# A change to a kernel

A Trainium2 kernel in raw Bass. Each change is traced through the code before it is run; then its result is given, and at the end why.

## The inputs

From the reference program:

~~~python
kernel_name = 'mk_gnn_preln_d2_gnn_r8_71c7cb'
~~~

The reference program's inputs, by name, type and shape:

~~~text
x: float32 [1024, 512]
src: int32 [16384]
dst: int32 [16384]
L0_gnn_Wq: float32 [512, 512]
L0_gnn_bq: float32 [512]
L0_gnn_Wk: float32 [512, 512]
L0_gnn_bk: float32 [512]
L0_gnn_Wv: float32 [512, 512]
L0_gnn_bv: float32 [512]
L1_gnn_W1: float32 [512, 512]
L1_gnn_b1: float32 [512]
L1_gnn_gamma: float32 [512]
L1_gnn_beta: float32 [512]
L1_gnn_W2: float32 [512, 512]
L1_gnn_b2: float32 [512]
~~~

## The kernel

This version passes the check below. Parts that the changes do not touch are left out, as marked.

~~~python
from contextlib import ExitStack
import concourse.bass as bass
from concourse import mybir
P = 128
N = 1024
D = 512
E = 16384
NT = N // P
KC = D // P
NCH = E // P
HALF = 512
UNROLL = 4
RING = 4
BLOCKS = (7, 0, 1, 2, 3, 4, 5, 6)
QUOTAS = (3, 2, 2, 2, 2, 2, 2, 1)
TURNS = ((0, 1, 2, 3), (4, 5), (6, 7))
KV_BANKS = 3
LOADS = 2
XT = 4
EXACT = 4096.0
SCALE = float(D) ** -0.5
NEG = -1.0e6
EPS = 1e-5
ALU = mybir.AluOpType
ACT = mybir.ActivationFunctionType
AX = mybir.AxisListType
# ... lines 27 to 33 left out
def gnn_kernel(nc, x, src, dst, Wq, bq, Wk, bk, Wv, bv, W1, b1, gamma, beta, W2, b2, out):
    ctx = ExitStack()
    def sb(name, shape, dt, where=ctx):
        return where.enter_context(nc.sbuf_tensor(name, shape, dt))
    def shared(*groups):
        made = []
        for g in groups:
            s = ExitStack()
            made += [sb(name, shape, dt, s) for name, shape, dt in g]
            s.close()
        return made
    def hold(name, kib):
        sb(name, [P, 256 * kib], F32)
# ... lines 47 to 58 left out
    qh, src_oh, edge_i, edge_f = shared(
        [("qh", [P, NT, 2, KC * P], F32R)],
        [("src_oh", [P, RING, UNROLL, N], BF16)],
        [("edge_i", [P, 2, P], I32), ("edge_f", [P, 2, P], F32)])
# ... lines 63 to 67 left out
    T = sb("T", [P, 2, N], F32)
    cnt16 = sb("cnt16", [P, NT, N], I16)
    adj = sb("adj", [P, NT, N], U8)
    xt = sb("xt", [P, XT, D], F32)
# ... lines 72 to 79 left out
    vb = sb("vb", [P, 2, D], F32)
    bias_row = sb("bias_row", [P, 2, D], F32)
    ident = sb("ident", [P, P], F32)
    identb = sb("identb", [P, P], BF16)
    zerob = sb("zerob", [P, P], BF16)
    ones = sb("ones", [P, P], F32)
    half_pow = sb("half_pow", [P, NT], F32)
# ... lines 87 to 95 left out
    lsum = sb("lsum", [P, 4, NT], F32)
    lnc = sb("lnc", [P, 6, NT], F32)
    deg = sb("deg", [P, NT], F32)
    dinv = sb("dinv", [P, NT], F32)
# ... lines 100 to 102 left out
    bnst = sb("bnst", [P, 2, 6], F32)
    bnag = sb("bnag", [P, NT, 2], F32)
    bnc = sb("bnc", [P, 4, KC], F32)
    lnb = sb("lnb", [P, 4, NT], F32)
    ps = ctx.enter_context(nc.psum_tensor("ps", [P, 8, HALF], F32))
    bank = lambda b: ps[:, b, :]
    sem_names = """ident_ready iota_ready consts item_raw item_biased item_hi item_lo cnt_act cnt_dve edges_in x_in0 x_in1 x_in2 x_in3 wA_in0 wA_in1 wB_in0 wB_in1 w2_in0 w2_in1 w_hi w_lo bcol_in bias_in b1_in
    edge_f_ready ecol_ps ecol_ready span_ready span_max bounds_ready onehots onehots_used c_done c16
    adjT_ready adj_ps adj_evac  dinv_ready ln_sum ln_mean ln_sq ln_coef h_ready hT_ps hT_hi hT_lo
    kv_ps q_ps q_hi q_lo s_ps mask_set masked top_ready exp_done rinv_ready pT_ps p_hi p_lo
    pv_ps x1_ready bn_ready ln2_coef h2_ready h2T_ps h2T_hi h2T_lo w1_ps h1_tmp h1_hi h1_lo
    diag_ready bc_ps bc_ready cnt_ready agg1_ps g_ready gstat z_coef z_ready z_hi z_lo w2_ps h2b_tmp h2b_hi h2b_lo
    agg2_ps out_ready out_done0 out_done1 out_done2 out_done3 small pool_small flag_max flag_ready res_ready res_used vb_small""".split()
    S = {n: ctx.enter_context(nc.semaphore(n)) for n in sem_names}
    kv = [("k", n, c) if what == "k" else ("v", KC * n + c, 0) for n in range(2) for what in "kv" for c in range(KC)]
    behind = [kv[sum(QUOTAS[:i]):sum(QUOTAS[:i + 1])] for i in range(NT)]
    kv_bank = lambda item: 5 + kv.index(item) % KV_BANKS
    EARLY = len(TURNS[0])
    items = []
    for i in range(NT):
        items += [("h", t, 0) for t in (TURNS[i] if 0 < i < len(TURNS) else ())] + behind[i]
    nth = lambda item: items.index(item) + 1
    turn_bank = lambda t: (2, 3, 5, 6)[t] if t < EARLY else 2 + t % 2
    q_bank = lambda g: 4 + g if g < KC else 6 + g % 2
    adj_bank = lambda i: 4 - i % 2
    def item_dest(item, part):
        what, n, c = item
        if what == "h":
            return hT[:, part, :, n * P:(n + 1) * P]
        return kT[:, part, c, n * HALF:(n + 1) * HALF] if what == "k" else v[:, n, part, :]
    weights = [(Wk, wA, wA_raw, "wA_in", 16), (Wv, wB, wB_raw, "wB_in", 16), (Wq, wA, wA_raw, "wA_in", 32),
               (W1, wB, wB_raw, "wB_in", 32), (W2, w2, w2_raw, "w2_in", 16)]
    def weight_load(i, j, what):
        k = KC // LOADS
        w, raw = weights[i][1:3]
        at, part = {"hi": (w, 0), "lo": (w, 1), "raw": (raw, 1)}[what]
        return at[:, part, j * k:(j + 1) * k, :]
    ACT_COUNTS, DVE_COUNTS = (0, 1, 2, 3), (4, 5, 6, 7)
    SPLIT_Q = next(i for i in range(NT) if kv[-KC - 1] in behind[i])
    block = ctx.enter_context(nc.Block())
    @block.sync
    def _(sp):
        sp.dma_start(edge_i[:, 0, :], dst.rearrange("(c j) -> c j", j=P)).then_inc(S["edges_in"], 16)
        sp.dma_start(edge_i[:, 1, :], src.rearrange("(c j) -> c j", j=P)).then_inc(S["edges_in"], 16)
        def load_x(n):
            if XT <= n < NT + XT:
                sp.wait_ge(S["h_ready"], n - XT + 1)
            if n >= NT + XT:
                sp.wait_ge(S["x1_ready"], n - NT - XT + 1)
            sp.dma_start(xt[:, n % XT, :], x[(n % NT) * P:(n % NT + 1) * P, :]).then_inc(S[f"x_in{n % XT}"], 16)
        def load_w(i):
            k = KC // LOADS
            for j in range(LOADS):
                sp.dma_start(weight_load(i, j, "raw"), weights[i][0].rearrange("(k p) n -> p k n", p=P)[
                    :, j * k:(j + 1) * k, :]).then_inc(S[f"{weights[i][3]}{j}"], 16)
# ... lines 158 to 183 left out
        for u in range(XT):
            sp.wait_ge(S[f"out_done{u}"], 16 * NT // XT)
    @block.gpsimd
    def _(pool):
        def pw(out_, in_, w):
            return pool.tensor_tensor(out_, in_, half_pow[:, 0:w], ALU.pow)
        pool.memset(ident[:, :], 0.0).then_inc(S["small"], 1)
        pool.iota(blk0[:, :], pattern=[[P, NT]], base=0, channel_multiplier=0,
                  allow_small_or_imprecise_dtypes=True)
        pool.iota(chunk1[:, 0:1], pattern=[[0, 1]], base=1, channel_multiplier=1,
                  allow_small_or_imprecise_dtypes=True)
        pool.iota(chunk1[:, 1:2], pattern=[[0, 1]], base=NCH, channel_multiplier=-1,
                  allow_small_or_imprecise_dtypes=True).then_inc(S["iota_ready"], 1)
        pool.wait_ge(S["small"], 1)
        pool.affine_select(out=ident[:, :], in_=ident[:, :], compare_op=ALU.not_equal, fill=1.0, base=0,
                           pattern=[[-1, P]], channel_multiplier=1).then_inc(S["ident_ready"], 1)
        pool.iota(iota[:, :], pattern=[[1, N]], base=0, channel_multiplier=0,
                  allow_small_or_imprecise_dtypes=True).then_inc(S["iota_ready"], 1)
        pool.memset(zerob[:, :], 0.0)
        pool.memset(half_pow[:, :], -0.5).then_inc(S["consts"], 1)
        pool.wait_ge(S["span_ready"], 1)
        pool.partition_all_reduce(spanr[:, :, :].rearrange("p a b -> p (a b)"),
                                  span[:, :, :].rearrange("p a b -> p (a b)"), P,
                                  bass.bass_isa.ReduceOp.max).then_inc(S["span_max"], 1)
        pool.wait_ge(S["ident_ready"], 1)
        pool.tensor_copy(identb[:, :], ident[:, :])
        pool.memset(ones[:, :], 1.0).then_inc(S["consts"], 1)
        n_small = [0]
        def step(ins):
            n_small[0] += 1
            ins.then_inc(S["pool_small"], 1)
            pool.wait_ge(S["pool_small"], n_small[0])
        def ln1_mean(t):
            pool.wait_ge(S["ln_sum"], t + 1)
            pool.tensor_scalar(lnc[:, 0, t:t + 1], lsum[:, 0, t:t + 1], -1.0 / D, 0.0, ALU.mult,
                               ALU.add).then_inc(S["ln_mean"], 1)
        def ln1_coef(t):
            pool.wait_ge(S["ln_sq"], t + 1)
            step(pool.tensor_scalar(lnc[:, 1, t:t + 1], lsum[:, 1, t:t + 1], 1.0 / D, EPS, ALU.mult, ALU.add))
            step(pw(lnc[:, 2, t:t + 1], lnc[:, 1, t:t + 1], 1))
            pool.tensor_tensor(lnc[:, 3, t:t + 1], lnc[:, 0, t:t + 1], lnc[:, 2, t:t + 1],
                               ALU.mult).then_inc(S["ln_coef"], 1)
        def split_w(i):
            for j in range(LOADS):
                pool.wait_ge(S["w_hi"], i * LOADS + j + 1)
                pool.tensor_tensor(weight_load(i, j, "lo"), weight_load(i, j, "raw"), weight_load(i, j, "hi").bitcast(F32),
                                   ALU.subtract).then_inc(S["w_lo"], 1)
        def split_item(item):
            i = nth(item)
            buf = vb[:, i % 2, :]
            if item[0] == "v":
                pool.wait_ge(S["item_raw"], i)
                pool.tensor_tensor(buf, buf, bias_row[:, 0, :], ALU.add).then_inc(S["item_biased"], 1)
            pool.wait_ge(S["item_hi"], i)
            if item[0] == "h":
                buf = buf.rearrange("p (k n) -> p k n", k=KC)
            pool.tensor_tensor(item_dest(item, 1), buf, item_dest(item, 0).bitcast(F32),
                               ALU.subtract).then_inc(S["item_lo"], 1)
        for t in TURNS[0]:
            ln1_mean(t)
            ln1_coef(t)
        split_w(0)
        split_w(1)
        pool.wait_ge(S["bias_in"], 16)
        for i in range(NT):
            if 0 < i < len(TURNS):
                for t in TURNS[i]:
                    split_item(("h", t, 0))
            if i + 1 < len(TURNS):
                for t in TURNS[i + 1]:
                    ln1_mean(t)
                    ln1_coef(t)
            for item in behind[i]:
                split_item(item)
            if i == SPLIT_Q:
                split_w(2)
        pool.wait_ge(S["flag_max"], 1)
        pw(dinv[:, :], deg[:, :], NT).then_inc(S["dinv_ready"], 1)
        pool.partition_all_reduce(degm[:, 2:3], degm[:, 1:2], P,
                                  bass.bass_isa.ReduceOp.max).then_inc(S["flag_max"], 1)
        def mask_fill(t):
            if t >= 2:
                pool.wait_ge(S["pT_ps"], t - 1)
            pool.memset(T[:, t % 2, :], NEG / SCALE).then_inc(S["mask_set"], 1)
        def ln2_coef(t):
            pool.wait_ge(S["bn_ready"], t + 1)
            step(pool.tensor_scalar(lnb[:, 0, t:t + 1], bnag[:, t, 1:2], 1.0, EPS, ALU.mult, ALU.add))
            step(pw(lnb[:, 1, t:t + 1], lnb[:, 0, t:t + 1], 1))
            step(pool.tensor_scalar(lnb[:, 2, t:t + 1], bnag[:, t, 0:1], -1.0, 0.0, ALU.mult, ALU.add))
            pool.tensor_tensor(lnb[:, 3, t:t + 1], lnb[:, 2, t:t + 1], lnb[:, 1, t:t + 1],
                               ALU.mult).then_inc(S["ln2_coef"], 1)
        mask_fill(0)
        mask_fill(1)
        split_w(3)
        for t in range(NT):
            ln2_coef(t)
# ... lines 280 to 294 left out
    def _(act):
        def split_w(i):
            for j in range(LOADS):
                act.wait_ge(S[f"{weights[i][3]}{j}"], weights[i][4])
                act.activation(weight_load(i, j, "hi"), weight_load(i, j, "raw"),
                               ACT.Copy).then_inc(S["w_hi"], 1)
        def hT_hi(t):
            act.wait_ge(S["hT_ps"], t + 1)
            act.activation(hT[:, 0, :, t * P:(t + 1) * P], bank(turn_bank(t)).rearrange("p (k n) -> p k n", k=KC),
                           ACT.Copy).then_inc(S["hT_hi"], 1)
        def adj_out(i):
            act.wait_ge(S["adj_ps"], i + 1)
            act.activation(adj[:, :, BLOCKS[i] * P:(BLOCKS[i] + 1) * P],
                           bank(adj_bank(i)).bitcast(BF16).rearrange("p (s n) -> p s n", s=NT),
                           ACT.Copy).then_inc(S["adj_evac"], 1)
        def layer_norm(t):
            h = T[:, (t % KC) // 2, (t % 2) * D:(t % 2 + 1) * D]
            act.wait_ge(S[f"x_in{t % XT}"], 16 * (t // XT + 1))
            if t >= KC:
                act.wait_ge(S["hT_ps"], t - KC + 1)
            act.activation(h, xt[:, t % XT, :], ACT.Copy, accum_out=lsum[:, 0, t:t + 1]).then_inc(S["ln_sum"], 1)
            act.wait_ge(S["ln_mean"], t + 1)
            act.activation(h, xt[:, t % XT, :], ACT.Square, bias=lnc[:, 0, t:t + 1],
                           accum_out=lsum[:, 1, t:t + 1]).then_inc(S["ln_sq"], 1)
            act.wait_ge(S["ln_coef"], t + 1)
            act.activation(h, xt[:, t % XT, :], ACT.Relu, bias=lnc[:, 3, t:t + 1],
                           scale=lnc[:, 2, t:t + 1]).then_inc(S["h_ready"], 1)
        def counts(i):
            b = BLOCKS[i]
            act.wait_ge(S["c_done"], i + 1)
            act.activation(cnt16[:, b, :], ps[:, 0:2, :].rearrange("p a n -> p (a n)"), ACT.Copy,
                           accum_out=deg[:, b:b + 1]).then_inc(S["c16"], 1)
        def hi_of(item):
            i = nth(item)
            act.wait_ge(*((S["item_biased"], item[1] + 1) if item[0] == "v" else (S["item_raw"], i)))
            buf = vb[:, i % 2, :]
            if item[0] == "h":
                buf = buf.rearrange("p (k n) -> p k n", k=KC)
            act.activation(item_dest(item, 0), buf, ACT.Copy).then_inc(S["item_hi"], 1)
        late = []
        def take(item):
# ... lines 336 to 338 left out
            if i > 2:
                act.wait_ge(S["item_lo"], i - 2)
            if what == "k":
                ins = act.activation(vb[:, i % 2, :], bank(kv_bank(item)), ACT.Identity, bias=bcol[:, 1, c:c + 1])
            else:
                ins = act.activation(vb[:, i % 2, :], bank(turn_bank(n) if what == "h" else kv_bank(item)), ACT.Copy)
            ins.then_inc(S["item_raw"], 1)
            while late:
                hi_of(late.pop())
            if what == "v":
                late.append(item)
            else:
                hi_of(item)
        for t in TURNS[0]:
            layer_norm(t)
        split_w(0)
        act.wait_ge(S["bcol_in"], 64)
        for i in range(NT):
            if i < len(TURNS):
                for t in TURNS[i]:
                    hT_hi(t) if t < EARLY else take(("h", t, 0))
            counts(i)
            if i == 0:
                split_w(1)
            if i + 1 < len(TURNS):
                for t in TURNS[i + 1]:
                    layer_norm(t)
            if i >= 2:
                adj_out(i - 2)
            for item in behind[i]:
                take(item)
            while late:
                hi_of(late.pop())
# ... lines 372 to 374 left out
        adj_out(NT - 1)
        def q_hi(g):
            n, c = divmod(g, KC)
            act.wait_ge(S["q_ps"], g + 1)
            act.activation(qh[:, 4 * n:4 * n + 4, 0, c * P:(c + 1) * P], bank(q_bank(g)), ACT.Identity,
                           bias=bcol[:, 0, c:c + 1]).then_inc(S["q_hi"], 1)
        for g in range(KC):
            q_hi(g)
        def softmax_exp(t):
            act.wait_ge(S["top_ready"], t + 1)
            act.activation(T[:, t % 2, :], T[:, t % 2, :], ACT.Exp, bias=smx[:, 1, t:t + 1], scale=SCALE,
                           accum_out=smx[:, 2, t:t + 1]).then_inc(S["exp_done"], 1)
        def p_hi(t):
            act.wait_ge(S["pT_ps"], t + 1)
            if t >= 2:
                act.wait_ge(S["pv_ps"], t - 1)
            act.activation(pT[:, t % 2, 0, :, :], ps[:, 4:6, :].rearrange("p a (k n) -> p (a k) n", n=P),
                           ACT.Copy).then_inc(S["p_hi"], 1)
        def h2_relu(t):
            act.wait_ge(S["ln2_coef"], t + 1)
            if t >= 1:
                act.wait_ge(S["h2T_ps"], t)
            act.activation(ht[:, :], x1[:, t, :], ACT.Relu, bias=lnb[:, 3, t:t + 1],
                           scale=lnb[:, 1, t:t + 1]).then_inc(S["h2_ready"], 1)
        def h2T_hi(t):
            act.wait_ge(S["h2T_ps"], t + 1)
            if t >= 1:
                act.wait_ge(S["w1_ps"], t)
            act.activation(hnT[:, 0, :], bank(7), ACT.Copy).then_inc(S["h2T_hi"], 1)
        def h1_hi(t):
            act.wait_ge(S["h1_tmp"], t + 1)
            act.activation(qh[:, t, 0, :], vb[:, t % 2, :], ACT.Copy, scale=dinv[:, t:t + 1]).then_inc(S["h1_hi"], 1)
        def count_parts(blocks):
            for b in blocks:
                act.activation(cnt[:, b, :], cnt16[:, b, :], ACT.Copy).then_inc(S["cnt_act"], 1)
        act.wait_ge(S["dinv_ready"], 1)
        for i in range(NT + 2):
# ... lines 412 to 414 left out
            if i == 1:
                q_hi(KC + 2)
                q_hi(KC + 3)
            if 1 <= i <= NT:
                p_hi(i - 1)
            if i == 0:
                q_hi(KC)
                q_hi(KC + 1)
            if i < NT:
                softmax_exp(i)
            if i == 0:
                split_w(3)
            if i == 3:
                split_w(4)
            if i >= 2:
                h1_hi(i - 2)
            if i == NT - 1:
                act.wait_ge(S["s_ps"], NT)
                count_parts(ACT_COUNTS)
        act.wait_ge(S["bc_ps"], 1)
        act.activation(T[:, 1, :], ps[:, 4:6, :].rearrange("p a n -> p (a n)"), ACT.Copy).then_inc(S["bc_ready"], 1)
        for c in range(KC):
            act.wait_ge(S["z_coef"], c + 1)
            act.activation(g32[:, c, :], g32[:, c, :], ACT.Relu, bias=bnc[:, 3, c:c + 1],
                           scale=bnc[:, 2, c:c + 1]).then_inc(S["z_ready"], 1)
            act.wait_ge(S["z_ready"], c + 1)
            act.activation(zT[:, 0, c, :], g32[:, c, :], ACT.Copy).then_inc(S["z_hi"], 1)
        for t in range(NT):
            act.wait_ge(S["h2b_tmp"], t + 1)
            act.activation(qh[:, t, 0, :], vb[:, t % 2, :], ACT.Copy, scale=dinv[:, t:t + 1]).then_inc(S["h2b_hi"], 1)
    @block.vector
    def _(dve):
        n_small = [0]
        def step(ins):
            n_small[0] += 1
            ins.then_inc(S["vb_small"], 1)
            dve.wait_ge(S["vb_small"], n_small[0])
# ... lines 452 to 467 left out
        step(dve.scalar_tensor_tensor(out=lim[0:1, 1, :], in0=lim[0:1, 0, :], scalar=1.0, in1=spanr[0:1, 0, :],
                                      op0=ALU.add, op1=ALU.max))
# ... lines 470 to 472 left out
        def adj_cols(i):
            b = BLOCKS[i]
            dve.wait_ge(S["c16"], i + 1)
            if i >= 2:
                dve.wait_ge(S["adj_ps"], i - 1)
            dve.tensor_scalar(adjT[:, i % 2, :], cnt16[:, b, :], 1.0, None, ALU.min).then_inc(S["adjT_ready"], 1)
            dve.wait_ge(S["adjT_ready"], i + 1)
            dve.tensor_tensor(cnt16[:, b, b * P:(b + 1) * P], cnt16[:, b, b * P:(b + 1) * P], identb[:, :], ALU.add)
        def hT_lo(t):
            dve.wait_ge(S["hT_hi"], t + 1)
            dve.tensor_tensor(hT[:, 1, :, t * P:(t + 1) * P],
                              bank(turn_bank(t)).rearrange("p (k n) -> p k n", k=KC),
                              hT[:, 0, :, t * P:(t + 1) * P].bitcast(F32), ALU.subtract).then_inc(S["hT_lo"], 1)
        made = dve.alloc_register("made")
        dve.reg_mov(made, 0)
        dve.wait_ge(S["iota_ready"], 2)
        dve.wait_ge(S["consts"], 2)
        for i, b in enumerate(BLOCKS):
            if i >= 2:
                adj_cols(i - 2)
            first = dve.value_load(lohi[0:1, b:b + 1], min_val=0, max_val=NCH - 1)
            end = dve.value_load(lohi[0:1, NT + b:NT + b + 1], min_val=1, max_val=NCH)
            with dve.Fori(first // UNROLL, (end + UNROLL - 1) // UNROLL) as c:
# ... lines 496 to 503 left out
                    iota[:, b * P:(b + 1) * P].rearrange("p (o n) -> p o n", o=1).to_broadcast([P, UNROLL, P]),
                    ecol[:, 0, bass.ds(c * UNROLL, UNROLL)].rearrange("p (n o) -> p n o", o=1).to_broadcast(
                        [P, UNROLL, P]), ALU.is_equal)
                last.then_inc(S["onehots"], 1)
                dve.reg_add(made, made, 1)
            if i == 0:
                for t in TURNS[0]:
                    hT_lo(t)
        adj_cols(NT - 2)
        adj_cols(NT - 1)
        step(dve.tensor_scalar(deg[:, :], deg[:, :], 1.0, None, ALU.add))
        dve.tensor_reduce(degm[:, 1:2], deg[:, :], AX.X, ALU.max).then_inc(S["flag_max"], 1)
        dve.wait_ge(S["flag_max"], 1)
        dve.wait_ge(S["flag_max"], 2)
        step(dve.tensor_scalar(degm[0:1, 3:4], degm[0:1, 2:3], EXACT, None, ALU.is_gt))
        dve.tensor_copy(flag[0:1, 0:1], degm[0:1, 3:4]).then_inc(S["flag_ready"], 1)
        def q_lo(g):
            n, c = divmod(g, KC)
            at = lambda part: qh[:, 4 * n:4 * n + 4, part, c * P:(c + 1) * P]
            dve.wait_ge(S["q_hi"], g + 1)
            dve.scalar_tensor_tensor(out=at(1), in0=bank(q_bank(g)).rearrange("p (t n) -> p t n", t=4),
                                     scalar=bcol[:, 0, c:c + 1], in1=at(0).bitcast(F32), op0=ALU.add,
                                     op1=ALU.subtract).then_inc(S["q_lo"], 1)
        dve.wait_ge(S["bcol_in"], 64)
        for g in range(KC):
            q_lo(g)
        def mask_and_max(t):
            dve.wait_ge(S["mask_set"], t + 1)
            dve.wait_ge(S["s_ps"], t + 1)
            dve.copy_predicated(T[:, t % 2, :], adj[:, t, :],
                                ps[:, 2 * (t % 2):2 * (t % 2) + 2, :].rearrange("p a n -> p (a n)")
                                ).then_inc(S["masked"], 1)
            dve.wait_ge(S["masked"], t + 1)
            step(dve.tensor_reduce(smx[:, 0, t:t + 1], T[:, t % 2, :], AX.X, ALU.max))
            dve.tensor_scalar(smx[:, 1, t:t + 1], smx[:, 0, t:t + 1], -SCALE, None, ALU.mult).then_inc(S["top_ready"], 1)
        def p_lo(t):
            dve.wait_ge(S["p_hi"], t + 1)
            dve.tensor_tensor(pT[:, t % 2, 1, :, :], ps[:, 4:6, :].rearrange("p a (k n) -> p (a k) n", n=P),
                              pT[:, t % 2, 0, :, :].bitcast(F32), ALU.subtract).then_inc(S["p_lo"], 1)
            dve.wait_ge(S["exp_done"], t + 1)
            dve.reciprocal(smx[:, 3, t:t + 1], smx[:, 2, t:t + 1]).then_inc(S["rinv_ready"], 1)
        def residual(t):
            n = NT + t
            dve.wait_ge(S[f"x_in{n % XT}"], 16 * (n // XT + 1))
            dve.wait_ge(S["rinv_ready"], t + 1)
            dve.wait_ge(S["pv_ps"], t + 1)
            dve.scalar_tensor_tensor(out=x1[:, t, :], in0=bank(6), scalar=smx[:, 3, t:t + 1], in1=xt[:, n % XT, :],
                                     op0=ALU.mult, op1=ALU.add).then_inc(S["x1_ready"], 1)
            dve.wait_ge(S["x1_ready"], t + 1)
            step(dve.bn_stats(bnst[:, 0, :], x1[:, t, :]))
            dve.bn_aggr(bnag[:, t, :], bnst[:, 0:1, :]).then_inc(S["bn_ready"], 1)
            dve.wait_ge(S["bn_ready"], t + 1)
        def h2T_lo(t):
            dve.wait_ge(S["h2T_hi"], t + 1)
            dve.tensor_tensor(hnT[:, 1, :], bank(7), hnT[:, 0, :].bitcast(F32), ALU.subtract).then_inc(S["h2T_lo"], 1)
        def h1_out(t):
            dve.wait_ge(S["w1_ps"], t + 1)
            dve.tensor_tensor(vb[:, t % 2, :], bank(7), bias_row[:, 1, :], ALU.add).then_inc(S["h1_tmp"], 1)
            dve.wait_ge(S["h1_hi"], t + 1)
            dve.scalar_tensor_tensor(out=qh[:, t, 1, :], in0=vb[:, t % 2, :], scalar=dinv[:, t:t + 1],
                                     in1=qh[:, t, 0, :].bitcast(F32), op0=ALU.mult,
                                     op1=ALU.subtract).then_inc(S["h1_lo"], 1)
        dve.wait_ge(S["b1_in"], 16)
        for i in range(NT + 2):
            if i >= 2:
                h2T_lo(i - 2)
            if i == 1:
                q_lo(KC + 2)
                q_lo(KC + 3)
            if 1 <= i <= NT:
                p_lo(i - 1)
            if i == 0:
                q_lo(KC)
                q_lo(KC + 1)
            if i < NT:
                mask_and_max(i)
            if i >= 2:
                h1_out(i - 2)
            if i == NT - 1:
                for b in DVE_COUNTS:
                    dve.tensor_copy(cnt[:, b, :], cnt16[:, b, :]).then_inc(S["cnt_dve"], 1)
                dve.wait_ge(S["pT_ps"], NT - 1)
                for b in range(NT):
# ... lines 587 to 590 left out
        def z_lo(c):
            dve.wait_ge(S["z_hi"], c + 1)
            dve.tensor_tensor(zT[:, 1, c, :], g32[:, c, :], zT[:, 0, c, :].bitcast(F32),
                              ALU.subtract).then_inc(S["z_lo"], 1)
        dve.wait_ge(S["flag_ready"], 1)
        large = dve.value_load(flag[0:1, 0:1], min_val=0, max_val=1)
        def rest_of_counts(g, cols, h_cols=None):
            with dve.If(large > 0):
                with dve.Fori(0, NT) as d:
                    dve.wait_ge(S["res_used"], d + g * NT + 1)
                    w = cols.stop - cols.start
                    if h_cols:
                        dve.tensor_copy(res_h[:, :, :], qh[:, bass.ds(d, 1), :, h_cols].rearrange(
                            "p t a n -> p (t a) n").bitcast(F32))
                    dve.tensor_tensor(res[:, 0:w], cnt16[:, bass.ds(d, 1), cols].rearrange("p t n -> p (t n)"),
                                      cnt[:, bass.ds(d, 1), cols].rearrange("p t n -> p (t n)").bitcast(F32),
                                      ALU.subtract).then_inc(S["res_ready"], 1)
        dve.wait_ge(S["cnt_act"], len(ACT_COUNTS))
        dve.wait_ge(S["bc_ready"], 1)
        for c in range(KC):
            for n in range(2):
# ... lines 612 to 614 left out
                dve.tensor_tensor(g32[:, c, n * HALF:(n + 1) * HALF], bank(g),
                                  T[:, 1, n * HALF:(n + 1) * HALF], ALU.mult).then_inc(S["g_ready"], 1)
                dve.wait_ge(S["g_ready"], g + 1)
                step(dve.bn_stats(bnst[:, n, :], g32[:, c, n * HALF:(n + 1) * HALF]))
            dve.bn_aggr(bnag[:, c, :], bnst[:, :, :]).then_inc(S["gstat"], 1)
            dve.wait_ge(S["gstat"], c + 1)
            if c >= 1:
                z_lo(c - 1)
        z_lo(KC - 1)
        dve.wait_ge(S["bias_in"], 32)
        for t in range(NT):
            dve.wait_ge(S["w2_ps"], t + 1)
            dve.tensor_tensor(vb[:, t % 2, :], bank(t), bias_row[:, 0, :], ALU.add).then_inc(S["h2b_tmp"], 1)
            dve.wait_ge(S["h2b_hi"], t + 1)
            dve.scalar_tensor_tensor(out=qh[:, t, 1, :], in0=vb[:, t % 2, :], scalar=dinv[:, t:t + 1],
                                     in1=qh[:, t, 0, :].bitcast(F32), op0=ALU.mult,
                                     op1=ALU.subtract).then_inc(S["h2b_lo"], 1)
        for t in range(NT):
            rest_of_counts(2 * KC + t, slice(t * P, (t + 1) * P))
            dve.wait_ge(S["agg2_ps"], t + 1)
            if t >= XT:
                dve.wait_ge(S[f"out_done{t % XT}"], 16 * (t // XT))
            dve.scalar_tensor_tensor(out=xt[:, t % XT, :], in0=bank(t), scalar=dinv[:, t:t + 1],
                                     in1=x1[:, t, :], op0=ALU.mult, op1=ALU.add).then_inc(S["out_ready"], 1)
    @block.tensor
    def _(pe):
        def three(out_, stat, mov, first, last):
            pe.matmul(out_, stat(1), mov(0), start=first, stop=False)
            pe.matmul(out_, stat(0), mov(1), start=False, stop=False)
            return pe.matmul(out_, stat(0), mov(0), start=False, stop=last)
# ... lines 645 to 649 left out
        def hT_turn(t):
            pe.wait_ge(S["h_ready"], t + 1)
            if t == EARLY:
                pe.wait_ge(S["hT_lo"], EARLY)
            if t >= EARLY + 2:
                pe.wait_ge(S["item_raw"], nth(("h", t - 2, 0)))
            for k in range(KC):
                m = pe.transpose(bank(turn_bank(t))[:, k * P:(k + 1) * P],
                                 T[:, (t % KC) // 2, (t % 2) * D + k * P:(t % 2) * D + (k + 1) * P], ident[:, :])
            m.then_inc(S["hT_ps"], 1)
        def adj_turn(i):
            pe.wait_ge(S["adjT_ready"], i + 1)
            if i == 1:
                pe.wait_ge(S["item_raw"], nth(("h", NT - 1, 0)))
            if i >= 2:
                pe.wait_ge(S["adj_evac"], i - 1)
            for s in range(NT):
                m = pe.transpose(bank(adj_bank(i)).bitcast(BF16)[:, s * P:(s + 1) * P],
                                 adjT[:, i % 2, s * P:(s + 1) * P], identb[:, :])
            m.then_inc(S["adj_ps"], 1)
        pe.wait_ge(S["ecol_ready"], 1)
        pe.wait_ge(S["bounds_ready"], 1)
        pe.wait_ge(S["consts"], 2)
        pe.sem_inc(S["onehots_used"], RING)
        used = pe.alloc_register("used")
        pe.reg_mov(used, 0)
        def kv_product(item):
            what, n, c = item
            g = kv.index(item)
            if g == 0:
                pe.wait_ge(S["hT_lo"], EARLY)
                pe.wait_ge(S["w_lo"], LOADS)
            if item == ("v", 0, 0):
                pe.wait_ge(S["w_lo"], 2 * LOADS)
            if item == ("k", 1, 0):
                pe.wait_ge(S["item_lo"], nth(("h", NT - 1, 0)))
            if g >= KV_BANKS:
                pe.wait_ge(S["item_raw"], nth(kv[g - KV_BANKS]))
            for k in range(KC):
                if what == "k":
# ... lines 690 to 723 left out
                kv_product(item)
        adj_turn(NT - 2)
        adj_turn(NT - 1)
        def q_product(g):
            n, c = divmod(g, KC)
            if g == 0:
                pe.wait_ge(S["w_lo"], 3 * LOADS)
                pe.wait_ge(S["adj_evac"], NT - 1)
                pe.wait_ge(S["item_raw"], len(items))
            if g >= KC:
                pe.wait_ge(S["q_lo"], {0: 3, 1: 4, 2: 5, 3: 6}[g - KC])
            for k in range(KC):
                m = three(bank(q_bank(g)), lambda a: wA[:, a, k, c * P:(c + 1) * P],
                          lambda a: hT[:, a, k, n * HALF:(n + 1) * HALF], k == 0, k == KC - 1)
            m.then_inc(S["q_ps"], 1)
        for g in range(KC):
            q_product(g)
        def scores(t):
            if t == 0:
                pe.wait_ge(S["q_lo"], KC)
                pe.wait_ge(S["c16"], NT)
                pe.wait_ge(S["item_lo"], len(items))
            if t == 4:
                pe.wait_ge(S["q_lo"], 2 * KC)
            if t >= 2:
                pe.wait_ge(S["masked"], t - 1)
            for n in range(2):
                for k in range(KC):
                    m = three(bank(2 * (t % 2) + n), lambda a: qh[:, t, a, k * P:(k + 1) * P],
                              lambda a: kT[:, a, k, n * HALF:(n + 1) * HALF], k == 0, k == KC - 1)
            m.then_inc(S["s_ps"], 1)
        def p_turn(t):
            pe.wait_ge(S["exp_done"], t + 1)
            if t == 0:
                pe.wait_ge(S["q_lo"], 2)
            if t >= 1:
                pe.wait_ge(S["p_lo"], t)
            for k in range(NT):
                m = pe.transpose(ps[:, 4 + k // 4, (k % 4) * P:(k % 4 + 1) * P], T[:, t % 2, k * P:(k + 1) * P],
                                 ident[:, :])
            m.then_inc(S["pT_ps"], 1)
        def weighted_v(t):
            pe.wait_ge(S["p_lo"], t + 1)
            if t == 0:
                pe.wait_ge(S["q_lo"], 2 * KC)
            if t >= 1:
                pe.wait_ge(S["x1_ready"], t)
            for k in range(NT):
                m = three(bank(6), lambda a: pT[:, t % 2, a, k, :], lambda a: v[:, k, a, :], k == 0, k == NT - 1)
            m.then_inc(S["pv_ps"], 1)
        def h2_turn(t):
            pe.wait_ge(S["h2_ready"], t + 1)
            if t >= 1:
                pe.wait_ge(S["h1_tmp"], t)
            for k in range(KC):
                m = pe.transpose(bank(7)[:, k * P:(k + 1) * P], ht[:, k * P:(k + 1) * P], ident[:, :])
            m.then_inc(S["h2T_ps"], 1)
        def times_w1(t):
            pe.wait_ge(S["h2T_lo"], t + 1)
            if t == 0:
                pe.wait_ge(S["w_lo"], 4 * LOADS)
            for k in range(KC):
                m = three(bank(7), lambda a: hnT[:, a, k * P:(k + 1) * P], lambda a: wB[:, a, k, :],
                          k == 0, k == KC - 1)
            m.then_inc(S["w1_ps"], 1)
        pe.wait_ge(S["flag_ready"], 1)
        large = pe.value_load(flag[0:1, 0:1], min_val=0, max_val=1)
        pe.sem_inc(S["res_used"], 1)
        def rest_of_counts(g, product):
            with pe.If(large > 0):
                with pe.Fori(0, NT) as d:
                    pe.wait_ge(S["res_ready"], d + g * NT + 1)
                    product(1, d)
                    product(0, d).then_inc(S["res_used"], 1)
        def agg1(groups, ds):
            for g in groups:
                c, n = divmod(g, 2)
                for d in ds:
                    if g == 0:
# ... lines 803 to 805 left out
                        else:
                            pe.wait_ge(S["cnt_dve"], DVE_COUNTS.index(d) + 1)
                    for a in (1, 0):
                        last = d == NT - 1 and a == 0
# ... lines 810 to 813 left out
                                      cnt[:, d, n * HALF:(n + 1) * HALF], start=(d == 0 and a == 1), stop=last)
                if NT - 1 in ds:
                    m.then_inc(S["agg1_ps"], 1)
        for i in range(NT):
            scores(i)
            if i == 0:
                q_product(KC)
                q_product(KC + 1)
            if i >= 2:
                h2_turn(i - 2)
            if i >= 1:
                p_turn(i - 1)
            if i == 1:
                q_product(KC + 2)
                q_product(KC + 3)
            if i >= 2:
# ... lines 830 to 853 left out
        def times_w2(t, ks):
            if 0 in ks:
                pe.wait_ge(S["g_ready"], t + 1)
            for k in ks:
                m = three(bank(t), lambda a: zT[:, a, k, t * P:(t + 1) * P], lambda a: w2[:, a, k, :],
                          k == 0, k == KC - 1)
            if KC - 1 in ks:
                m.then_inc(S["w2_ps"], 1)
        pe.wait_ge(S["w_lo"], 5 * LOADS)
        for k in range(2):
            pe.wait_ge(S["z_lo"], k + 1)
            for t in range(6):
                times_w2(t, (k,))
        for t in range(6, NT):
            times_w2(t, (0, 1))
# ... lines 869 to 893 left out
_INS = ["x", "src", "dst", "L0_gnn_Wq", "L0_gnn_bq", "L0_gnn_Wk", "L0_gnn_bk", "L0_gnn_Wv", "L0_gnn_bv",
        "L1_gnn_W1", "L1_gnn_b1", "L1_gnn_gamma", "L1_gnn_beta", "L1_gnn_W2", "L1_gnn_b2"]
def kernel(**inputs):
# ... lines 897 to 901 left out
    for name in _INS:
        a = np.ascontiguousarray(inputs[name])
        arrays[name + "_in"] = a
        args.append(nc.dram_tensor(name + "_in", a.shape, mybir.dt.from_np(a.dtype), kind="ExternalInput").ap())
    args.append(nc.dram_tensor("out_0", (N, D), F32, kind="ExternalOutput").ap())
# ... lines 907 to 910 left out
~~~

## The check

Each version is built for the chip and then run in the instruction-level simulator with its race detector on. The run must end, and the outputs must be finite and agree with the reference within bounds. A version can fail by a data race, a semaphore race, a deadlock, NaN or inf, wrong values, a read of memory that it has not written, or a refusal by the build. The simulator fills memory that was never written with NaN and refuses most reads of bytes that still belong to an earlier tile.

## Change 1, to the kernel above

~~~diff
--- before.py
+++ after.py
@@ -106,7 +106,7 @@
     lnb = sb("lnb", [P, 4, NT], F32)
     ps = ctx.enter_context(nc.psum_tensor("ps", [P, 8, HALF], F32))
     bank = lambda b: ps[:, b, :]
-    sem_names = """ident_ready iota_ready consts item_raw item_biased item_hi item_lo cnt_act cnt_dve edges_in x_in0 x_in1 x_in2 x_in3 wA_in0 wA_in1 wB_in0 wB_in1 w2_in0 w2_in1 w_hi w_lo bcol_in bias_in b1_in
+    sem_names = """ident_ready iota_ready zeros_ready consts item_raw item_biased item_hi item_lo cnt_act cnt_dve edges_in x_in0 x_in1 x_in2 x_in3 wA_in0 wA_in1 wB_in0 wB_in1 w2_in0 w2_in1 w_hi wk_lo w_lo bcol_in bias_in b1_in
     edge_f_ready ecol_ps ecol_ready span_ready span_max bounds_ready onehots onehots_used c_done c16
     adjT_ready adj_ps adj_evac  dinv_ready ln_sum ln_mean ln_sq ln_coef h_ready hT_ps hT_hi hT_lo
     kv_ps q_ps q_hi q_lo s_ps mask_set masked top_ready exp_done rinv_ready pT_ps p_hi p_lo
@@ -123,7 +123,7 @@
         items += [("h", t, 0) for t in (TURNS[i] if 0 < i < len(TURNS) else ())] + behind[i]
     nth = lambda item: items.index(item) + 1
     turn_bank = lambda t: (2, 3, 5, 6)[t] if t < EARLY else 2 + t % 2
-    q_bank = lambda g: 4 + g if g < KC else 6 + g % 2
+    q_bank = lambda g: (2, 6, 7, 5, 4, 7, 6, 7)[g]
     adj_bank = lambda i: 4 - i % 2
     def item_dest(item, part):
         what, n, c = item
@@ -194,20 +194,20 @@
                   allow_small_or_imprecise_dtypes=True)
         pool.iota(chunk1[:, 1:2], pattern=[[0, 1]], base=NCH, channel_multiplier=-1,
                   allow_small_or_imprecise_dtypes=True).then_inc(S["iota_ready"], 1)
+        pool.memset(zerob[:, :], 0.0).then_inc(S["zeros_ready"], 1)
         pool.wait_ge(S["small"], 1)
         pool.affine_select(out=ident[:, :], in_=ident[:, :], compare_op=ALU.not_equal, fill=1.0, base=0,
                            pattern=[[-1, P]], channel_multiplier=1).then_inc(S["ident_ready"], 1)
         pool.iota(iota[:, :], pattern=[[1, N]], base=0, channel_multiplier=0,
                   allow_small_or_imprecise_dtypes=True).then_inc(S["iota_ready"], 1)
-        pool.memset(zerob[:, :], 0.0)
-        pool.memset(half_pow[:, :], -0.5).then_inc(S["consts"], 1)
+        pool.memset(half_pow[:, :], -0.5)
+        pool.memset(ones[:, :], 1.0)
+        pool.wait_ge(S["ident_ready"], 1)
+        pool.tensor_copy(identb[:, :], ident[:, :]).then_inc(S["consts"], 1)
         pool.wait_ge(S["span_ready"], 1)
         pool.partition_all_reduce(spanr[:, :, :].rearrange("p a b -> p (a b)"),
                                   span[:, :, :].rearrange("p a b -> p (a b)"), P,
                                   bass.bass_isa.ReduceOp.max).then_inc(S["span_max"], 1)
-        pool.wait_ge(S["ident_ready"], 1)
-        pool.tensor_copy(identb[:, :], ident[:, :])
-        pool.memset(ones[:, :], 1.0).then_inc(S["consts"], 1)
         n_small = [0]
         def step(ins):
             n_small[0] += 1
@@ -223,6 +223,11 @@
             step(pw(lnc[:, 2, t:t + 1], lnc[:, 1, t:t + 1], 1))
             pool.tensor_tensor(lnc[:, 3, t:t + 1], lnc[:, 0, t:t + 1], lnc[:, 2, t:t + 1],
                                ALU.mult).then_inc(S["ln_coef"], 1)
+        def ln1(pair):
+            for t in pair:
+                ln1_mean(t)
+            for t in pair:
+                ln1_coef(t)
         def split_w(i):
             for j in range(LOADS):
                 pool.wait_ge(S["w_hi"], i * LOADS + j + 1)
@@ -239,10 +244,8 @@
                 buf = buf.rearrange("p (k n) -> p k n", k=KC)
             pool.tensor_tensor(item_dest(item, 1), buf, item_dest(item, 0).bitcast(F32),
                                ALU.subtract).then_inc(S["item_lo"], 1)
-        for t in TURNS[0]:
-            ln1_mean(t)
-            ln1_coef(t)
-        split_w(0)
+        ln1((0, 1))
+        ln1((2, 3))
         split_w(1)
         pool.wait_ge(S["bias_in"], 16)
         for i in range(NT):
@@ -250,9 +253,7 @@
                 for t in TURNS[i]:
                     split_item(("h", t, 0))
             if i + 1 < len(TURNS):
-                for t in TURNS[i + 1]:
-                    ln1_mean(t)
-                    ln1_coef(t)
+                ln1(TURNS[i + 1])
             for item in behind[i]:
                 split_item(item)
             if i == SPLIT_Q:
@@ -269,8 +270,7 @@
             pool.wait_ge(S["bn_ready"], t + 1)
             step(pool.tensor_scalar(lnb[:, 0, t:t + 1], bnag[:, t, 1:2], 1.0, EPS, ALU.mult, ALU.add))
             step(pw(lnb[:, 1, t:t + 1], lnb[:, 0, t:t + 1], 1))
-            step(pool.tensor_scalar(lnb[:, 2, t:t + 1], bnag[:, t, 0:1], -1.0, 0.0, ALU.mult, ALU.add))
-            pool.tensor_tensor(lnb[:, 3, t:t + 1], lnb[:, 2, t:t + 1], lnb[:, 1, t:t + 1],
+            pool.tensor_scalar(lnb[:, 3, t:t + 1], bnag[:, t, 0:1], lnb[:, 1, t:t + 1], -1.0, ALU.mult,
                                ALU.mult).then_inc(S["ln2_coef"], 1)
         mask_fill(0)
         mask_fill(1)
@@ -307,18 +307,21 @@
             act.activation(adj[:, :, BLOCKS[i] * P:(BLOCKS[i] + 1) * P],
                            bank(adj_bank(i)).bitcast(BF16).rearrange("p (s n) -> p s n", s=NT),
                            ACT.Copy).then_inc(S["adj_evac"], 1)
-        def layer_norm(t):
-            h = T[:, (t % KC) // 2, (t % 2) * D:(t % 2 + 1) * D]
-            act.wait_ge(S[f"x_in{t % XT}"], 16 * (t // XT + 1))
-            if t >= KC:
-                act.wait_ge(S["hT_ps"], t - KC + 1)
-            act.activation(h, xt[:, t % XT, :], ACT.Copy, accum_out=lsum[:, 0, t:t + 1]).then_inc(S["ln_sum"], 1)
-            act.wait_ge(S["ln_mean"], t + 1)
-            act.activation(h, xt[:, t % XT, :], ACT.Square, bias=lnc[:, 0, t:t + 1],
-                           accum_out=lsum[:, 1, t:t + 1]).then_inc(S["ln_sq"], 1)
-            act.wait_ge(S["ln_coef"], t + 1)
-            act.activation(h, xt[:, t % XT, :], ACT.Relu, bias=lnc[:, 3, t:t + 1],
-                           scale=lnc[:, 2, t:t + 1]).then_inc(S["h_ready"], 1)
+        def layer_norms(pair):
+            h = lambda t: T[:, (t % KC) // 2, (t % 2) * D:(t % 2 + 1) * D]
+            for t in pair:
+                act.wait_ge(S[f"x_in{t % XT}"], 16 * (t // XT + 1))
+                if t >= KC:
+                    act.wait_ge(S["hT_ps"], t - KC + 1)
+                act.activation(h(t), xt[:, t % XT, :], ACT.Copy, accum_out=lsum[:, 0, t:t + 1]).then_inc(S["ln_sum"], 1)
+            for t in pair:
+                act.wait_ge(S["ln_mean"], t + 1)
+                act.activation(h(t), xt[:, t % XT, :], ACT.Square, bias=lnc[:, 0, t:t + 1],
+                               accum_out=lsum[:, 1, t:t + 1]).then_inc(S["ln_sq"], 1)
+            for t in pair:
+                act.wait_ge(S["ln_coef"], t + 1)
+                act.activation(h(t), xt[:, t % XT, :], ACT.Relu, bias=lnc[:, 3, t:t + 1],
+                               scale=lnc[:, 2, t:t + 1]).then_inc(S["h_ready"], 1)
         def counts(i):
             b = BLOCKS[i]
             act.wait_ge(S["c_done"], i + 1)
@@ -349,9 +352,9 @@
                 late.append(item)
             else:
                 hi_of(item)
-        for t in TURNS[0]:
-            layer_norm(t)
+        layer_norms((0, 1))
         split_w(0)
+        layer_norms((2, 3))
         act.wait_ge(S["bcol_in"], 64)
         for i in range(NT):
             if i < len(TURNS):
@@ -361,8 +364,7 @@
             if i == 0:
                 split_w(1)
             if i + 1 < len(TURNS):
-                for t in TURNS[i + 1]:
-                    layer_norm(t)
+                layer_norms(TURNS[i + 1])
             if i >= 2:
                 adj_out(i - 2)
             for item in behind[i]:
@@ -378,7 +380,7 @@
             act.wait_ge(S["q_ps"], g + 1)
             act.activation(qh[:, 4 * n:4 * n + 4, 0, c * P:(c + 1) * P], bank(q_bank(g)), ACT.Identity,
                            bias=bcol[:, 0, c:c + 1]).then_inc(S["q_hi"], 1)
-        for g in range(KC):
+        for g in range(KC + 1):
             q_hi(g)
         def softmax_exp(t):
             act.wait_ge(S["top_ready"], t + 1)
@@ -418,7 +420,6 @@
             if 1 <= i <= NT:
                 p_hi(i - 1)
             if i == 0:
-                q_hi(KC)
                 q_hi(KC + 1)
             if i < NT:
                 softmax_exp(i)
@@ -426,13 +427,15 @@
                 split_w(3)
             if i == 3:
                 split_w(4)
+            if i == NT + 1:
+                act.wait_ge(S["bc_ps"], 1)
+                act.activation(T[:, 1, :], ps[:, 4:6, :].rearrange("p a n -> p (a n)"),
+                               ACT.Copy).then_inc(S["bc_ready"], 1)
             if i >= 2:
                 h1_hi(i - 2)
             if i == NT - 1:
                 act.wait_ge(S["s_ps"], NT)
                 count_parts(ACT_COUNTS)
-        act.wait_ge(S["bc_ps"], 1)
-        act.activation(T[:, 1, :], ps[:, 4:6, :].rearrange("p a n -> p (a n)"), ACT.Copy).then_inc(S["bc_ready"], 1)
         for c in range(KC):
             act.wait_ge(S["z_coef"], c + 1)
             act.activation(g32[:, c, :], g32[:, c, :], ACT.Relu, bias=bnc[:, 3, c:c + 1],
@@ -486,7 +489,7 @@
         made = dve.alloc_register("made")
         dve.reg_mov(made, 0)
         dve.wait_ge(S["iota_ready"], 2)
-        dve.wait_ge(S["consts"], 2)
+        dve.wait_ge(S["consts"], 1)
         for i, b in enumerate(BLOCKS):
             if i >= 2:
                 adj_cols(i - 2)
@@ -507,6 +510,10 @@
                 last.then_inc(S["onehots"], 1)
                 dve.reg_add(made, made, 1)
             if i == 0:
+                for j in range(LOADS):
+                    dve.wait_ge(S["w_hi"], j + 1)
+                    dve.tensor_tensor(weight_load(0, j, "lo"), weight_load(0, j, "raw"),
+                                      weight_load(0, j, "hi").bitcast(F32), ALU.subtract).then_inc(S["wk_lo"], 1)
                 for t in TURNS[0]:
                     hT_lo(t)
         adj_cols(NT - 2)
@@ -525,7 +532,7 @@
                                      scalar=bcol[:, 0, c:c + 1], in1=at(0).bitcast(F32), op0=ALU.add,
                                      op1=ALU.subtract).then_inc(S["q_lo"], 1)
         dve.wait_ge(S["bcol_in"], 64)
-        for g in range(KC):
+        for g in range(KC + 1):
             q_lo(g)
         def mask_and_max(t):
             dve.wait_ge(S["mask_set"], t + 1)
@@ -573,7 +580,6 @@
             if 1 <= i <= NT:
                 p_lo(i - 1)
             if i == 0:
-                q_lo(KC)
                 q_lo(KC + 1)
             if i < NT:
                 mask_and_max(i)
@@ -622,13 +628,18 @@
                 z_lo(c - 1)
         z_lo(KC - 1)
         dve.wait_ge(S["bias_in"], 32)
-        for t in range(NT):
-            dve.wait_ge(S["w2_ps"], t + 1)
-            dve.tensor_tensor(vb[:, t % 2, :], bank(t), bias_row[:, 0, :], ALU.add).then_inc(S["h2b_tmp"], 1)
-            dve.wait_ge(S["h2b_hi"], t + 1)
-            dve.scalar_tensor_tensor(out=qh[:, t, 1, :], in0=vb[:, t % 2, :], scalar=dinv[:, t:t + 1],
-                                     in1=qh[:, t, 0, :].bitcast(F32), op0=ALU.mult,
-                                     op1=ALU.subtract).then_inc(S["h2b_lo"], 1)
+        for t in range(NT + 1):
+            if t < NT:
+                dve.wait_ge(S["w2_ps"], t + 1)
+                if t >= 2:
+                    dve.wait_ge(S["h2b_lo"], t - 1)
+                dve.tensor_tensor(vb[:, t % 2, :], bank(t), bias_row[:, 0, :], ALU.add).then_inc(S["h2b_tmp"], 1)
+            if t >= 1:
+                u = t - 1
+                dve.wait_ge(S["h2b_hi"], u + 1)
+                dve.scalar_tensor_tensor(out=qh[:, u, 1, :], in0=vb[:, u % 2, :], scalar=dinv[:, u:u + 1],
+                                         in1=qh[:, u, 0, :].bitcast(F32), op0=ALU.mult,
+                                         op1=ALU.subtract).then_inc(S["h2b_lo"], 1)
         for t in range(NT):
             rest_of_counts(2 * KC + t, slice(t * P, (t + 1) * P))
             dve.wait_ge(S["agg2_ps"], t + 1)
@@ -669,7 +680,8 @@
             m.then_inc(S["adj_ps"], 1)
         pe.wait_ge(S["ecol_ready"], 1)
         pe.wait_ge(S["bounds_ready"], 1)
-        pe.wait_ge(S["consts"], 2)
+        pe.wait_ge(S["zeros_ready"], 1)
+        pe.wait_ge(S["consts"], 1)
         pe.sem_inc(S["onehots_used"], RING)
         used = pe.alloc_register("used")
         pe.reg_mov(used, 0)
@@ -678,9 +690,9 @@
             g = kv.index(item)
             if g == 0:
                 pe.wait_ge(S["hT_lo"], EARLY)
+                pe.wait_ge(S["wk_lo"], LOADS)
+            if item == ("v", 0, 0):
                 pe.wait_ge(S["w_lo"], LOADS)
-            if item == ("v", 0, 0):
-                pe.wait_ge(S["w_lo"], 2 * LOADS)
             if item == ("k", 1, 0):
                 pe.wait_ge(S["item_lo"], nth(("h", NT - 1, 0)))
             if g >= KV_BANKS:
@@ -727,35 +739,40 @@
         def q_product(g):
             n, c = divmod(g, KC)
             if g == 0:
-                pe.wait_ge(S["w_lo"], 3 * LOADS)
+                pe.wait_ge(S["w_lo"], 2 * LOADS)
+                pe.wait_ge(S["item_lo"], nth(("h", NT - 1, 0)))
+            if 1 <= g < KC:
+                pe.wait_ge(S["item_raw"], nth(kv[g - KC]))
+            if g == KC:
                 pe.wait_ge(S["adj_evac"], NT - 1)
-                pe.wait_ge(S["item_raw"], len(items))
-            if g >= KC:
-                pe.wait_ge(S["q_lo"], {0: 3, 1: 4, 2: 5, 3: 6}[g - KC])
+            if g > KC:
+                pe.wait_ge(S["q_lo"], max(h for h in range(g) if q_bank(h) == q_bank(g)) + 1)
             for k in range(KC):
                 m = three(bank(q_bank(g)), lambda a: wA[:, a, k, c * P:(c + 1) * P],
                           lambda a: hT[:, a, k, n * HALF:(n + 1) * HALF], k == 0, k == KC - 1)
             m.then_inc(S["q_ps"], 1)
-        for g in range(KC):
+        for g in range(KC + 1):
             q_product(g)
         def scores(t):
             if t == 0:
                 pe.wait_ge(S["q_lo"], KC)
                 pe.wait_ge(S["c16"], NT)
                 pe.wait_ge(S["item_lo"], len(items))
-            if t == 4:
-                pe.wait_ge(S["q_lo"], 2 * KC)
+            if t == 1:
+                pe.wait_ge(S["adj_evac"], NT)
             if t >= 2:
                 pe.wait_ge(S["masked"], t - 1)
             for n in range(2):
                 for k in range(KC):
+                    if (n, k) == (1, KC - 1) and t >= 2:
+                        h2_turn(t - 2)
                     m = three(bank(2 * (t % 2) + n), lambda a: qh[:, t, a, k * P:(k + 1) * P],
                               lambda a: kT[:, a, k, n * HALF:(n + 1) * HALF], k == 0, k == KC - 1)
             m.then_inc(S["s_ps"], 1)
         def p_turn(t):
             pe.wait_ge(S["exp_done"], t + 1)
             if t == 0:
-                pe.wait_ge(S["q_lo"], 2)
+                pe.wait_ge(S["q_lo"], KC + 1)
             if t >= 1:
                 pe.wait_ge(S["p_lo"], t)
             for k in range(NT):
@@ -765,7 +782,7 @@
         def weighted_v(t):
             pe.wait_ge(S["p_lo"], t + 1)
             if t == 0:
-                pe.wait_ge(S["q_lo"], 2 * KC)
+                pe.wait_ge(S["q_lo"], 2 * KC - 1)
             if t >= 1:
                 pe.wait_ge(S["x1_ready"], t)
             for k in range(NT):
@@ -773,6 +790,8 @@
             m.then_inc(S["pv_ps"], 1)
         def h2_turn(t):
             pe.wait_ge(S["h2_ready"], t + 1)
+            if t == 0:
+                pe.wait_ge(S["q_lo"], 2 * KC)
             if t >= 1:
                 pe.wait_ge(S["h1_tmp"], t)
             for k in range(KC):
@@ -781,7 +800,7 @@
         def times_w1(t):
             pe.wait_ge(S["h2T_lo"], t + 1)
             if t == 0:
-                pe.wait_ge(S["w_lo"], 4 * LOADS)
+                pe.wait_ge(S["w_lo"], 3 * LOADS)
             for k in range(KC):
                 m = three(bank(7), lambda a: hnT[:, a, k * P:(k + 1) * P], lambda a: wB[:, a, k, :],
                           k == 0, k == KC - 1)
@@ -817,10 +836,7 @@
         for i in range(NT):
             scores(i)
             if i == 0:
-                q_product(KC)
                 q_product(KC + 1)
-            if i >= 2:
-                h2_turn(i - 2)
             if i >= 1:
                 p_turn(i - 1)
             if i == 1:
@@ -859,7 +875,7 @@
                           k == 0, k == KC - 1)
             if KC - 1 in ks:
                 m.then_inc(S["w2_ps"], 1)
-        pe.wait_ge(S["w_lo"], 5 * LOADS)
+        pe.wait_ge(S["w_lo"], 4 * LOADS)
         for k in range(2):
             pe.wait_ge(S["z_lo"], k + 1)
             for t in range(6):
~~~

### Trace

1. Hunks in order.
- Names: adds `zeros_ready` and `wk_lo`.
- `q_bank`: now (2, 6, 7, 5, 4, 7, 6, 7).
- Pool constants: `zerob` moves up; `half_pow`, `ones` and `identb` share one `consts` increment.
- Pool LN1: `ln1(pair)`; `split_w(0)` leaves Pool.
- `ln2_coef`: two operations become one.
- ACT: `layer_norms(pair)`; `split_w(0)` between pairs; `q_hi(4)` earlier; the `bc_ps` copy into `T[:, 1, :]` now precedes `h1_hi(7)`.
- DVE: `consts` wait 1; Wk low part with `wk_lo`; `q_lo(4)` earlier; skewed h2b loop over `vb`.
- PE: waits on `consts`, `wk_lo` and `w_lo` renumbered; `q_product` waits replaced; `h2_turn` moved into `scores`; waits on `q_lo` and `adj_evac` moved.

2. Constants. `zerob` is written under `zeros_ready`, for which PE waits. `half_pow`, `ones` and `identb` follow in that order, and the increment sits on the `identb` copy. Does that increment cover `ones`? The Trainium skill's GPSIMD page says that each Q7 core starts its share of the next instruction after finishing its share of the present one, and that completion needs all eight cores. All three are partition-local, so the last one's completion covers the others. `identb` reads `ident` after `ident_ready`, which is set by the affine select. `consts` now reaches 1, and both printed waits ask for 1. None of these instructions waits for `span_ready`, so no cycle starts here.

3. Weight counts. Pool increments `w_lo` for weights 1, 2, 3, 4, giving totals 2, 4, 6, 8. PE asks 2 for Wv, `2 * LOADS` = 4 for Wq, 6 for W1 and 8 for W2. All match. `w_hi` is still made for weights 0 to 4 in order on ACT, and Pool's `i * LOADS + j + 1` still names the correct load (3 and 4 for Wv). DVE waits `w_hi` 1 and 2 for Wk; ACT had waited on `wA_in0` and `wA_in1`, so the DMA is covered as well. PE's `wk_lo` wait of 2 is met by two increments from one engine. The SP conditions for reloading wA are left out; nothing printed shows them counting on `w_lo`.

4. Can the Wk work on DVE lock up? It stands after block 7's one-hot loop and before `hT_lo`. `kv_product` at g = 0 already waits for `hT_lo` 4, made later on the same queue. ACT's `split_w(0)` needs only `layer_norms((0, 1))` and the DMA. No new dependence of the one-hot loop appears.

5. Paired layer norm. ACT emits `ln_sum` 1, 2; Pool emits `ln_mean` 1, 2; ACT squares both with `ln_sq` 1, 2; Pool gives `ln_coef` 1, 2; ACT applies Relu. Each wait has its producer earlier in the other queue. For t = 4 and 5, `hT_ps` 1 and 2 free the T quarters; for 6 and 7 it is 3 and 4. The three writes of one quarter are separated by the round trips through `ln_mean` and `ln_coef`.

6. Banks of q, first half. g = 0 uses bank 2, last used by h turn 6. PE waits `item_lo` at h7's number, and Pool's low part follows ACT's raw copy of h6, so bank 2 is free. The same wait completes `hT`. g = 1, 2, 3 use banks 6, 7, 5 and wait for `kv[-3]`, `kv[-2]`, `kv[-1]`, that is indices 13, 14, 15, whose banks are 5 + 1, 5 + 2, 5 + 0. They agree exactly. g = 4 uses bank 4, used by even adjacency turns; `adj_evac` 7 includes turn 6. Turn 7 stays in bank 3.

7. Second half. g = 5 in bank 7 waits `q_lo` 3 (last user 2); g = 6 in bank 6 waits 2 (user 1); g = 7 in bank 7 waits 6 (user 5). `q_lo` follows `q_hi`, so both readers are done. ACT and DVE each run g = 0..4, then 5 in trip 0, then 6 and 7 in trip 1, the order in which PE makes them. `p_turn(0)` needs banks 4 and 5, users 4 and 3: `q_lo` 5 covers. `weighted_v(0)` needs bank 6, user 6: `q_lo` 7 covers.

8. Removed waits in `scores`. Banks 2 and 3 at t = 1: `q_lo` 4 came at t = 0 and covers bank 2, and `adj_evac` 8 covers bank 3. The t = 4 wait for `q_lo` 8 is gone; is `qh` of tiles 4..7 then unguarded? `h2_turn(0)`, inside `scores(2)` on the same PE queue, waits for `q_lo` 8, which also frees bank 7. It closes.

9. `h2_turn` inside an open group. At t = 2 the transposes go to bank 7 while the group is in bank 1; at t = 3 the group is in bank 3, at t = 7 also bank 3. The PSUM page makes the cleared zero region one bank, so the open sum survives. Could it deadlock? `h2_ready` for t - 2 needs the residual of t - 2. The old PE order had `h2_turn(i - 2)` ahead of `p_turn(i - 1)`, so that product is already issued in an earlier trip. DVE's trip t opens with `h2T_lo(t - 2)`, ahead of `mask_and_max(t)`, so its residual did not need `s_ps` of t. At ACT trip 7 the wait for `s_ps` 8 stands at the end; the exact place of `h2_relu` lies in omitted lines 412 to 414.

10. `ln2_coef`. mean × rstd × -1 equals the old product. `lnb[:, 1]` is complete through `step`, and a [P, 1] pointer with an immediate is an ordinary scalar pair. `h2_relu` reads only rows 1 and 3.

11. The bc copy. T's half 1 was last read by `p_turn(7)`, and ACT's `p_hi(7)` waited `pT_ps` 8 in trip 8, before trip 9. `h1_hi(7)` now waits for `bc_ps`. If PE issued bc behind a use of `h1_lo` 8, a cycle would arise; PE lines 830 to 853 are left out and this is not guessed. Printed lines show `diag` work on DVE at trip 7, well before `h1_out(7)`, so the inputs do not need `h1_hi(7)`.

12. Skewed h2b loop. Trip 0: tmp(0) into vb 0. Trip 1: tmp(1) into vb 1, then lo(0). Trip 2: waits `h2b_lo` 1, issued in trip 1, then tmp(2) into vb 0. lo(0) itself waited for `h2b_hi` 1, so ACT's reading is covered. Trip 7 waits 6, made by lo(5) in trip 6; trip 8 does lo(7). ACT's order of `h2b_tmp` 1..8 is met without a cycle.

13. Weighing. Every printed count and bank closes. The riskiest new access is the early use of banks 6, 7, 5 by q, closed by `pe.wait_ge(S["item_raw"], nth(kv[g - KC]))`. The remaining doubt is the omitted place of the bc product and the SP reload waits. The forecast is that the version passes.

Verdict before the run: it passes the check (chance of passing: 80 in 100).

### Result

The version passed the check.

## Why change 1 passed

A near version failed with a data race:

~~~text
RaceCondition: Single-core race (core 0)
WRITE(vb) without proper synchronization with prior op READ(vb) which is DVE instruction #369, but this WRITE is only synchronized with DVE instructions through #367.
Prior Instruction I-2245 : DVE TensorScalarPtr wait:S[h2b_hi]>=1 out=[dt.float32r@qh_set+512:[[8192, 128], [1, 512]]] in=[dt.float32@vb_set:[[1024, 128], [1, 512]], dt.float32@dinv_set:[[8, 128], [1, 1]], dt.float32@qh_set:[[8192, 128], [1, 512]]] op0=AluOpType.mult reverse0=False op1=AluOpType.subtract reverse1=False apply_transpose=False is_tensor_scalar_addr=False is_scalar_tensor_tensor=True is_tensor_tensor_scan=False negate_second_output=False  update:S[h2b_lo]++1
[cut]
~~~

From that version to this one:

~~~diff
--- before.py
+++ after.py
@@ -632,4 +632,6 @@
             if t < NT:
                 dve.wait_ge(S["w2_ps"], t + 1)
+                if t >= 2:
+                    dve.wait_ge(S["h2b_lo"], t - 1)
                 dve.tensor_tensor(vb[:, t % 2, :], bank(t), bias_row[:, 0, :], ALU.add).then_inc(S["h2b_tmp"], 1)
             if t >= 1:
~~~

The place that the near version breaks is the skewed h2b loop on DVE. In trip t it first writes `vb[:, t % 2, :]` by the `h2b_tmp` add, then runs the subtract for `u = t - 1`. From t = 2 on, the add overwrites the half of `vb` that the subtract for t - 2 read one trip earlier.

ACT's read of that half is covered, since DVE waited `h2b_hi` before that subtract. DVE's own read is covered only by the added `if t >= 2: dve.wait_ge(S["h2b_lo"], t - 1)`: at t = 2 it asks for 1, which the subtract of u = 0 gives on completion.

The near version lacks those two lines. Its message names the two accesses that they order: a WRITE of `vb` against a prior READ of `vb`, I-2245, which waits `h2b_hi` >= 1, reads `vb_set` from its start and updates `h2b_lo`. That is the subtract of u = 0; the message's line for the write is cut, but the next write of that half on the DVE queue is the add of t = 2. The rule, from the message, is that queue order on DVE does not count as synchronization for this write after read.

In the version before the change the subtract for t stood between the two adds as well, but the next add's half was the other one, and the wait on `h2b_hi` for t + 1 fell between the subtract of t and the add of t + 2.

On a chip. No chip run of this version is shown, and a pass in the simulator leaves that open.

The trace in hindsight. Step 12 decided it: it ran trips 0, 1, 2, 7 and 8 and quoted the `h2b_lo` values 1 and 6 correctly, though it stressed ACT's reading more than DVE's own. Step 13 named q's early banks as the riskiest access; the near run shows that the `vb` reuse was fragile.

Step 11 rested on left-out lines for the place of the bc product and for the `diag` work, of which only the loop's head is printed, step 3 for SP's reload waits, and step 9 for the place of `h2_relu`. The pass settles these for the simulator: no deadlock and no race arose there.

To carry over. When a loop on one engine is skewed so that a later trip's write reuses a buffer half that the same engine read one trip before, check for a wait or an explicit drain that covers that read, for example a wait on its own completion semaphore.
